# A change to a kernel

A Trainium2 kernel in raw Bass. Each change is traced through the code before it is run; then its result is given, and at the end why.

## The inputs

From the reference program:

~~~python
kernel_name = 'mk_audio_tower_d1_tok_audfeat1024_r4_abd26c'
~~~

The reference program's inputs, by name, type and shape:

~~~text
x: float32 [16, 2048, 64]
L0_tok_W: float32 [1024, 256]
L0_tok_b: float32 [256]
L0_tok_gamma: float32 [1024]
L0_tok_beta: float32 [1024]
L0_attn_W_q: float32 [512, 256]
L0_attn_W_k: float32 [512, 256]
L0_attn_W_v: float32 [256, 256]
L0_attn_W_alpha_w: float32 [512, 256]
L0_attn_W_alpha_b: float32 [512]
L0_attn_W_o: float32 [256, 256]
L0_ffn_w_red: float32 [256, 16]
L0_ffn_wg: float32 [8, 16]
L0_ffn_W1: float32 [8, 256, 512]
L0_ffn_b1: float32 [8, 512]
L0_ffn_W2: float32 [8, 512, 256]
L0_ffn_b2: float32 [8, 256]
~~~

## The kernel

This version passes the check below. Parts that the changes do not touch are left out, as marked.

~~~python
from contextlib import ExitStack
import numpy as np
import concourse.bass as bass
from concourse import mybir
F32 = mybir.dt.float32
F16 = mybir.dt.float16
I32 = mybir.dt.int32
U32 = mybir.dt.uint32
ALU = mybir.AluOpType
ACT = mybir.ActivationFunctionType
AX = mybir.AxisListType.X
P = 128
B, L, DIN = 16, 2048, 64
# ... lines 14 to 16 left out
NTOK = (L - PATCH) // STRIDE + 1
KG = GROUP // P
KC = 2 * KG
D = 256
DC = D // P
HEADS, DH = 8, 64
HD = HEADS * DH
E, FF = 8, 512
FC = FF // P
TILES = 2 * B
# ... lines 27 to 32 left out
MIXC = D + E
SLOTS = (B * NTOK + E * (P - 1)) // P
RING = 6
# ... lines 36 to 52 left out
        self.engine, self.sem, self.per = engine, sem, per
# ... lines 54 to 62 left out
def build(nc, x, tok_W, tok_b, tok_gamma, tok_beta, W_q, W_k, W_v, W_aw, W_ab, W_o,
          w_red, wg, W1, b1, W2, b2, out):
    with ExitStack() as ctx:
        def sb(name, shape, dt=F32):
            return ctx.enter_context(nc.sbuf_tensor(name, shape, dt))
        def sem(name):
            return ctx.enter_context(nc.semaphore(name))
# ... lines 70 to 73 left out
        banks = ctx.enter_context(nc.psum_tensor("banks", [P, 8, 512], F32))
        rows = sb("rows", [P, TILES, ROWT])
        vo = sb("vo", [P, TILES, MIXC])
        w1h = sb("w1h", [P, E * DC, FF], F16)
        w1l = sb("w1l", [P, E * DC, FF], F16)
# ... lines 79 to 83 left out
        ident = sb("ident", [P, P])
# ... lines 85 to 100 left out
        wtok_h = early[:, 0:1024].bitcast(F16).rearrange("p (k d) -> p k d", k=KC)
        wtok_l = early[:, 1024:2048].bitcast(F16).rearrange("p (k d) -> p k d", k=KC)
        gT_h = early[:, 2048:2562].bitcast(F16).rearrange("p (k g) -> p k g", k=KG)
        gT_l = early[:, 2562:3076].bitcast(F16).rearrange("p (k g) -> p k g", k=KG)
# ... lines 105 to 111 left out
        wqka_h = proj[:, 0:1536].bitcast(F16).rearrange("p (c o) -> p c o", c=DC)
        wqka_l = proj[:, 1536:3072].bitcast(F16).rearrange("p (c o) -> p c o", c=DC)
        wv_h = sb("wv_h", [P, DC, D], F16)
        wv_l = sb("wv_l", [P, DC, D], F16)
        wo_h = sb("wo_h", [P, DC, MIXC], F16)
        wo_l = sb("wo_l", [P, DC, MIXC], F16)
        xn = sb("xn", [P, 2, D])
        xnT_h = sb("xnT_h", [P, DC, 2 * P], F16)
        xnT_l = sb("xnT_l", [P, DC, 2 * P], F16)
        u = sb("u", [P, DC, 2 * P])
        vT_h = sb("vT_h", [P, DC, 2 * P], F16)
        vT_l = sb("vT_l", [P, DC, 2 * P], F16)
# ... lines 124 to 133 left out
        stage1 = sb("stage1", [P, 512])
# ... lines 135 to 142 left out
        for (lo, hi), home, slots_ in zip(GATE_ROWS, (early[:, 3076:4100], proj[:, 0:1024]),
# ... lines 144 to 146 left out
            gates.append(dict(n=n, a=home[0:n, 0:T], b=home[0:n, T:2 * T], m=home[0:n, 2 * T:3 * T + 1], slots=slots_[0:n],
                              b_turned=banks[0:n, 0, 0:T], a_turned=banks[0:n, 0, T:2 * T]))
# ... lines 149 to 159 left out
        def over(cols):
            nonlocal at
            at += cols
            assert at <= TILES * MIXC
            return flat[:, at - cols:at]
        lg = over(256).rearrange("p (t e) -> p t e", e=E)
        oh = over(128).bitcast(F16).rearrange("p (t e) -> p t e", e=E)
        t8 = over(256).rearrange("p (t e) -> p t e", e=E)
        cum = over(256).rearrange("p (t e) -> p t e", e=E)
        cmp8 = over(SLOTS * E).rearrange("p (i e) -> p i e", e=E)
        rt = over(32 * 4)
        mx, mw, sumexp, posf = (rt[:, 32 * i:32 * i + 32] for i in range(4))
        tiles8, magic8 = over(8), over(8)
        padded = over(10)[:, 0:E + 1]
        starts = over(10)[:, 0:E + 1]
        slotf = over(SLOTS)
        posd, magic = over(32), over(32)
        slot_of, place_of = (over(16).bitcast(F16) for _ in range(2))
        score = over(32)
        score_parts = over(32).bitcast(F16).rearrange("p (h t) -> p h t", h=2)
        in_slot = early[:, 4096:4096 + TILES * SLOTS // 2].bitcast(F16).rearrange("p (g i t) -> p g i t", g=B, t=2)
        carried = early[:, 1536:1536 + 3 * TILES * SLOTS // 2].bitcast(F16).rearrange("p (g v i t) -> p g v i t",
                                                                                     g=B, v=3, t=2)
        at_place = proj[:, 0:TILES * P // 2].bitcast(F16).rearrange("p (g j t) -> p g j t", g=B, t=2)
        found_ids = banks[:, 5, 0:SLOTS]
        found_scores = banks[:, 7, 0:2 * SLOTS].rearrange("p (v i) -> p v i", v=2)
        score_high, empty, slot_id = over(SLOTS), over(SLOTS), over(SLOTS)
        slot_score = over(SLOTS)
        gather_id = over(SLOTS).bitcast(I32)
        store_id = over(SLOTS).bitcast(I32)
# ... lines 190 to 205 stand in the diff
        ids16 = sb("ids16", [P, TILES], F16)
        rank_w = sb("rank_w", [P, E])
        rank_w16 = sb("rank_w16", [P, E], F16)
        slot_no = sb("slot_no", [P, SLOTS])
        slot_twice = sb("slot_twice", [P, SLOTS, 2], F16)
        ii = sb("ii", [P, 2 * P], I32)
        place_twice = sb("place_twice", [P, P, 2], F16)
        wred_sb = sb("wred_sb", [P, DC, 16])
# ... lines 214 to 221 left out
        router_T = wbd[0:16].rearrange("p k m -> p (k m)")[:, 0:D + E]
        names = """consts consts2 const_steps_p wload raw_in_0 raw_in_1 raw_in_2 raw_in_3 raw_in_4 misc_in tok_b_in gamma_in beta_in tok_w_in wsplit_hi wsplit_lo
            factors_done gamma_wide_ready beta_wide_ready bias_ready colsum_ready wfull_ready tokw_hi tokw_lo tokw_lo_v tok_bias_done
            router_in router_norm router_root router_steps router_prep router_t router_centre router_weights router_mm router_done out_mm out_hi out_lo
            x_in xt_ready xt_hi xt_evac gst_done gst_moved gst_steps patch_steps patch_ready patch_root tok_done h_done ln_steps var_ready rstd_ready xn_ready
            xnt_ready xhi_done xlo_done q_ready k_ready al_ready q_copied qk_done al_copied act_steps
            ln_done sp_steps sp_done vt_ready u_steps u_done vh_done vl_done vo_ready vo_copied
            w_in w_hi w_lo
# ... lines 230 to 237 stand in the diff
            return banks[:, i, 0:n]
        def apart(engine, value):
            if not isinstance(value, int):
                value = engine.snap(engine.to_reg(value))
            engine.wait_ge(s["consts"], 1)
            return value
        block = ctx.enter_context(nc.Block())
        @block.sync
        def _(sp_):
            def load_raw(m, w):
                rows_ = 4 if m < 3 else 2
                at = 4 * m if m < 3 else 12 + 2 * (m - 3)
                sp_.dma_start(raw[:, at:at + rows_, :], w.rearrange("(o p) c -> p o c", p=P)).then_inc(s[f"raw_in_{m}"], 16)
            def load_x(b):
                if not (isinstance(b, int) and b == 0):
                    sp_.wait_ge(s["xt_ready"], 2 * b)
                    sp_.wait_ge(s["gst_done"], b)
                sp_.dma_start(xg, x[b].rearrange("(j g r) c -> g j (r c)", j=2, r=STRIDE)).then_inc(s["x_in"], 16)
            def move_stats(b):
                sp_.wait_ge(s["gst_done"], b + 1)
                sp_.dma_start(gst_next[0:P - 1, :, :], gst[1:P, :, :]).then_inc(s["gst_moved"], 16)
                sp_.dma_start(gst_next[P - 1:P, 0, :], gst[0:1, 1, :]).then_inc(s["gst_moved"], 16)
            def load_expert_part(n):
                if not (isinstance(n, int) and n == 0):
                    sp_.wait_ge(s["w_lo"], 2 * n)
                sp_.dma_start(stage1[:], W1.rearrange("e (c p) f -> (e c) p f", p=P)[n]).then_inc(s["w_in"], 16)
                sp_.dma_start(stage2[:].rearrange("p (q d) -> p q d", q=2),
                              W2.rearrange("e (n q p) d -> (e n) p q d", q=2, p=P)[n]).then_inc(s["w_in"], 16)
            def load_factor(dst, factor):
                return sp_.dma_start(dst[:], factor.rearrange("(d t) -> d t", t=PATCH).unsqueeze(0)
                                     .to_broadcast([2, DIN, PATCH]))
            load_factor(gam_raw, tok_gamma).then_inc(s["gamma_in"], 16)
            sp_.dma_start(wraw[DIN:P], tok_W.rearrange("(d k t) o -> t d k o", k=KC, t=2)[1]).then_inc(s["tok_w_in"], 16)
            load_x(0)
            load_factor(bet_raw, tok_beta).then_inc(s["beta_in"], 16)
            sp_.dma_start(tok_b_wide[:], tok_b.partition_broadcast(P)).then_inc(s["tok_b_in"], 16)
# ... lines 274 to 278 left out
            sp_.dma_start(alpha_bias[:], W_ab.partition_broadcast(P)).then_inc(s["misc_in"], 16)
# ... lines 280 to 283 left out
            with sp_.Fori(3, B) as b:
# ... lines 285 to 289 left out
            def store_gates(n):
                lo, hi = GATE_ROWS[n]
                sp_.wait_ge(s["lam_slots_done"], n + 1)
                sp_.dma_start(lam_by_chunk.rearrange("c b h s -> (b h) c s")[lo:hi], gates[n]["slots"]).then_inc(s["lam_out"], 16)
                sp_.wait_ge(s["lam_done"], n + 1)
                sp_.dma_start(lam_by_head[lo:hi], gates[n]["a"]).then_inc(s["lam_out"], 16)
            store_gates(0)
            sp_.wait_ge(s["tok_done"], TILES)
            sp_.wait_ge(s["lam_out"], 32)
            def load_tile_decays(p, k, first=False):
                if not first:
                    sp_.wait_ge(s["lam_used"], 4 * p + k - 3)
                sp_.dma_start(lam_tile[:, k, :], lam_by_chunk[CT * (k % 2):CT * (k % 2) + CT, 2 * p + k // 2]
                              .rearrange("c h s -> c (h s)").unsqueeze(1).to_broadcast([CT, CH, HEADS * SPAN])
                              ).then_inc(s[f"lam_in_{k}"], 16)
            def load_head_decays(p, half, first=False):
                if not first:
                    sp_.wait_ge(s["q_done"], 2 * p + half - 1)
                sp_.dma_start(lam_head[:, half, :],
# ... lines 309 to 320 left out
            assert FIRST == 2 * 6
            for p in range(1, 4):
                load_decays(p)
            store_gates(1)
            for p in range(4, 6):
                load_decays(p)
            sp_.wait_ge(s["lam_out"], 64)
            for p in range(6, PAIRS):
# ... lines 329 to 341 stand in the diff
            pe.wait_ge(s["consts"], 1)
            def keep_busy(n):
                for _ in range(n):
                    mm(bank(6), w1h[:, 0, 0:P], w1h[:, 0, :], start=True, stop=True)
            def keep_warm(n):
                for _ in range(n):
                    mm(bank(6, P), ident[:], ident[:], start=True, stop=True)
            def column_sums():
                pe.wait_ge(s["gamma_wide_ready"], 1)
                pe.wait_ge(s["tok_w_in"], 32)
                for k in range(KC):
                    last = mm(bank(4, D), gamma_wide[:, k, :], wraw[:, k, :], start=(k == 0), stop=(k == KC - 1))
                last.then_inc(s["colsum_ready"], 1)
            def beta_row():
                pe.wait_ge(s["beta_wide_ready"], 1)
                for k in range(KC):
                    last = mm(bank(1, D), beta_wide[:, k, :], wraw[:, k, :], start=(k == 0), stop=(k == KC - 1))
                last.then_inc(s["bias_ready"], 1)
            def turn_weights(n):
                if n >= 3:
                    pe.wait_ge(s["wsplit_lo"], n - 2)
                if n < 6:
                    m, c = n // 2, n % 2
                    pe.wait_ge(s[f"raw_in_{m}"], 16)
                    for o in range(4):
                        last = tr(bank(5 + n % 3)[:, o * P:o * P + P], raw[:, 4 * m + o, c * P:c * P + P], ident[:])
                else:
                    m = n - 6
                    pe.wait_ge(s[f"raw_in_{3 + m}"], 16)
                    for c in range(DC):
                        for o in range(2):
                            last = tr(bank(5 + n % 3)[:, c * D + o * P:c * D + o * P + P],
                                      raw[:, 12 + 2 * m + o, c * P:c * P + P], ident[:])
                last.then_inc(s["wload"], 1)
            def transpose_router():
                pe.wait_ge(s["wfull_ready"], KC)
                pe.wait_ge(s["router_prep"], 1)
                for c in range(DC):
                    tr(banks[0:16, 4, c * P:c * P + P], wred_sb[:, c, :], ident[:])
                tr(banks[0:16, 4, D:D + E], wg_sb[:, :], ident[0:E, 0:E]).then_inc(s["router_t"], 1)
            def multiply_router():
                pe.wait_ge(s["router_weights"], 2)
                for c in range(DC):
                    last = mm(banks[:, 4, c * E:c * E + E], router_T[:, c * P:c * P + P], router_T[:, D:D + E],
                              start=True, stop=True)
                last.then_inc(s["router_mm"], 1)
            def multiply_out():
                pe.wait_ge(s["raw_in_4"], 16)
                pe.wait_ge(s["router_done"], 1)
                for o in range(DC):
                    for c in range(DC):
                        last = mm(banks[:, 4, o * E:o * E + E], raw[:, 14 + c, o * P:o * P + P], wrg[:, c, :],
                                  start=(c == 0), stop=(c == DC - 1))
                last.then_inc(s["out_mm"], 1)
            def transpose_x(b, j):
# ... lines 397 to 400 left out
                for k in range(KG):
                    last = tr(bank(0)[:, k * P:k * P + P], xg[:, j, k * P:k * P + P], ident[:])
                last.then_inc(s["xt_ready"], 1)
            def tokenise(b, j):
# ... lines 405 to 408 left out
                for half in range(2):
                    for k in range(KG):
# ... lines 411 to 417 left out
                        for x_, w in ((gT_h, wtok_h), (gT_h, wtok_l), (gT_l, wtok_h)):
                            last = mm(bank(2 + j, D), x_[:, k, at:at + P], w[:, KG * half + k, :],
                                      start=(half == 0 and k == 0 and x_ is gT_h and w is wtok_h),
                                      stop=(half == 1 and k == KG - 1 and x_ is gT_l))
                last.then_inc(s["tok_done"], 1)
            def transpose_xn(b):
                if not (isinstance(b, int) and b == 0):
                    pe.wait_ge(s["xlo_done"], b)
                for j in range(2):
                    pe.wait_ge(s["xn_ready"], 2 * b + j + 1)
                    for c in range(DC):
                        last = tr(bank(1)[:, c * D + j * P:c * D + j * P + P], xn[:, j, c * P:c * P + P], ident[:])
                last.then_inc(s["xnt_ready"], 1)
            def three(dst, pairs):
                n = 3 * len(pairs)
                i = 0
                for lh, ll, rh, rl in pairs:
                    for a, c in ((lh, rh), (lh, rl), (ll, rh)):
                        last = mm(dst, a, c, start=(i == 0), stop=(i == n - 1))
                        i += 1
                return last
            def project(b, j, first=False, between=None):
# ... lines 440 to 444 left out
                for m in ((1, 2, 0), (2, 0, 1))[j]:
# ... lines 446 to 454 left out
                    three(bank(4 + m), [(xnT_h[:, c, j * P:j * P + P], xnT_l[:, c, j * P:j * P + P],
                                         wqka_h[:, c, m * HD:m * HD + HD], wqka_l[:, c, m * HD:m * HD + HD])
                                        for c in range(DC)]).then_inc(s[rdy], 1)
            def project_v(b, first=False):
                if not first:
                    pe.wait_ge(s["u_done"], b)
                for o in range(DC):
                    last = three(bank(7)[:, o * D:o * D + D],
                                 [(wv_h[:, c, o * P:o * P + P], wv_l[:, c, o * P:o * P + P], xnT_h[:, c, :], xnT_l[:, c, :])
                                  for c in range(DC)])
                last.then_inc(s["vt_ready"], 1)
# ... lines 466 to 474 left out
            def project_out_last(j):
                pe.wait_ge(s["vl_done"], B)
                pe.wait_ge(s["u_done"], B)
                if j == 1:
                    pe.wait_ge(s["vo_copied"], TILES - 1)
                out_half(j, 7).then_inc(s["vo_ready"], 1)
            def turn_gates(n):
                lo, hi = GATE_ROWS[n]
                pe.wait_ge(s["sp_done"], 2 * FIRST if n == 0 else TILES)
                if n == 0:
                    pe.wait_ge(s["xt_evac"], TILES)
                else:
                    pe.wait_ge(s["gate_args"], 2)
                for k, sums in enumerate((bsum, asum)):
                    for j in range(2):
                        at = k * T + j * P
                        last = tr(banks[0:hi - lo, 0, at:at + P], sums[:, j, lo:hi], ident[:])
                last.then_inc(s["ba_ready"], 1)
# ... lines 493 to 534 left out
            def transpose_h(t):
                if t >= 2:
                    pe.wait_ge(s["ht_copied"], t - 1)
                for c in range(DC):
                    last = tr(bank((1, 5)[t % 2])[:, c * P:c * P + P], rows[:, t, 2 + c * P:2 + c * P + P], ident[:])
                last.then_inc(s["ht_ready"], 1)
            def hidden_logits(t):
                pe.wait_ge(s["ht_copied"], t + 1)
                for c in range(DC):
                    mm(bank(2 + t % 2)[:, D:MIXC], hT[:, t % 4, c * P:c * P + P], wrg[:, c, :], start=False, stop=False)
            pe.wait_ge(s["h_done"], TILES)
            pe.wait_ge(s["xlo_done"], B)
            transpose_h(0)
            pe.wait_ge(s["al_copied"], TILES)
            keep_busy(8)
            def chunk_end(p, k):
# ... lines 551 to 554 left out
                if p == PAIRS - 1 and k == 2:
                    pe.wait_ge(s["vo_copied"], TILES)
                last = mm(bank(4, MIXC), ends[:, k, :], vo[:, 4 * p + k, :], start=(k % 2 == 0), stop=(k % 2 == 1))
                if k % 2 == 1:
                    last.then_inc(s["l_ready"], 1)
            def mix(p, k):
                t = 4 * p + k
                n, j = 2 * p + k // 2, k % 2
                if not (isinstance(p, int) and t < 2):
                    pe.wait_ge(s["h2_done"], t - 1)
                pe.wait_ge(s["es_ready"], t + 1)
                mm(bank(2 + k % 2, MIXC), wbd[:, k, :], vo[:, t, :], start=True, stop=False)
# ... lines 567 to 570 left out
                mm(bank(2 + k % 2, MIXC), qst[:, n % 2, j * P:j * P + P], lst[:, n % 2, :],
                   start=False, stop=True).then_inc(s["out_ready"], 1)
            def pair(p, ahead=True):
                for k in range(4):
# ... lines 575 to 579 left out
                    if 4 * p + k + 2 < TILES:
# ... lines 581 to 584 left out
                        project_out_last(0)
                    if (p, k) == (1, 0):
                        project_out_last(1)
            pe.wait_ge(s["consts2"], 1)
            pe.wait_ge(s["qk_done"], TILES)
            transpose_h(1)
            pe.wait_ge(s["q_copied"], TILES)
            pe.wait_ge(s["vo_copied"], TILES - 2)
            for k in range(4):
# ... lines 594 to 599 stand in the diff
            mm(bank(1, 256), count_rows[:, 1, :], ohf, start=True, stop=True).then_inc(s["counts"], 1)
            mm(bank(0, 256), count_rows[:, 0, :], ohf, start=True, stop=True).then_inc(s["counts"], 1)
            keep_busy(30)
            def find(dst, v, n):
                for q in range(4):
                    if n == 1:
                        pe.wait_ge(s["places_ready"], q + 1)
                    for t in range(8 * q, 8 * q + 8):
                        last = mm(dst, at_place[:, t // 2, :, t % 2],
                                  carried[:, t // 2, v:v + n, :, t % 2].rearrange("p v i -> p (v i)"),
                                  start=(t == 0), stop=(t == TILES - 1))
                return last
            pe.wait_ge(s["carried_ready"], 1)
            find(found_ids, 0, 1).then_inc(s["found_ready"], 1)
            keep_busy(10)
            pe.wait_ge(s["carried_ready"], 3)
            find(banks[:, 7, 0:2 * SLOTS], 1, 2).then_inc(s["scores_found"], 1)
            def transpose_rows(i):
                pe.wait_ge(s["xd_ready"], i + 1)
                if i >= 1:
                    pe.wait_ge(s["xdl_done"], i)
                for c in range(DC):
                    last = tr(bank(2)[:, c * P:c * P + P], xnD[:, c * P:c * P + P], ident[:])
# ... lines 623 to 644 stand in the diff
                    pe.wait_ge(s["y_steps"], i - 1)
                for f in range(FC):
                    for a, w_ in ((gh, w2h), (gh, w2l), (gl, w2h)):
                        last = mm(bank(3 + 3 * w, D), a[:, w, f, :], w_[:, bass.ds(e * FC + f, 1), :].rearrange("p a b -> p (a b)"),
                                  start=(f == 0 and w_ is w2h and a is gh), stop=(f == FC - 1 and a is gl))
                last.then_inc(s["m2_ready"], 1)
            pe.wait_ge(s["experts_ready"], 1)
# ... lines 652 to 668 stand in the diff
            act.dma_start(wraw[0:DIN], tok_W.rearrange("(d k t) o -> t d k o", k=KC, t=2)[0]).then_inc(s["tok_w_in"], 16)
            act.dma_start(wg_sb[:], wg).then_inc(s["router_in"], 16)
            act.dma_start(wred_sb[:], w_red.rearrange("(c p) g -> p c g", p=P)).then_inc(s["router_in"], 16)
            act.preload_act_table_set("natural_log_exp_and_others")
            act.wait_ge(s["consts"], 1)
            def weights_hi(n):
                act.wait_ge(s["wload"], n + 1)
                src = bank(5 + n % 3)
# ... lines 677 to 679 left out
                else:
                    dst = (wv_h[:], wo_h[:, :, 0:D])[n - 6]
                    src = src.rearrange("p (c o) -> p c o", c=DC)
                af(dst, src, ACT.Copy, scale=WS).then_inc(s["wsplit_hi"], 1)
            def out_weights_hi():
                act.wait_ge(s["out_mm"], 1)
                af(wo_h[:, :, D:MIXC], banks[:, 4, 0:DC * E].rearrange("p (c e) -> p c e", c=DC), ACT.Copy,
                   scale=WS).then_inc(s["out_hi"], 1)
            def token_weights_hi(k):
                act.wait_ge(s["wfull_ready"], k + 1)
                af(wtok_h[:, k, :], wfull[:, k, :], ACT.Copy).then_inc(s["tokw_hi"], 1)
            steps = Steps(act, s["act_steps"], 2)
            def keep_xT(b, j):
# ... lines 693 to 695 left out
                af(gT_h[:, :, j * P:j * P + P], bank(0).rearrange("p (k g) -> p k g", k=KG), ACT.Copy,
                   scale=XS).then_inc(s["xt_hi"], 1)
            def split_xn(b):
# ... lines 699 to 701 left out
                af(xnT_h[:].rearrange("p c t -> p (c t)"), bank(1), ACT.Copy).then_inc(s["xhi_done"], 1)
            def copy_q(b, j, first=False):
# ... lines 704 to 706 left out
                af(q_sb, bank(4), ACT.Copy).then_inc(s["q_copied"], 1)
            def log_part(b, j, first=False):
# ... lines 709 to 713 left out
                steps.step(af(sp, al, ACT.Abs))
                steps.settle()
                steps.step(af(sp, sp, ACT.Exp, scale=-1.0))
                steps.settle()
                steps.end()
                af(sp, sp, ACT.Ln, bias=one_col[:]).then_inc(s["ln_done"], 1)
            def split_v(b):
# ... lines 721 to 723 left out
                af(vT_h[:].rearrange("p c t -> p (c t)"), u[:].rearrange("p c t -> p (c t)"), ACT.Identity,
                   bias=minus_veps[:]).then_inc(s["vh_done"], 1)
            def keep_vo_half(b, j, at):
                af(vo[:, bass.ds(2 * b + j, 1), :].rearrange("p t d -> p (t d)"), bank(at, MIXC), ACT.Copy,
# ... lines 728 to 737 left out
            def negate_gates(n):
                act.wait_ge(s["ba_ready"], n + 1)
                if n == 1:
                    act.wait_ge(s["al_ready"], TILES)
                af(gates[n]["a"], gates[n]["a_turned"], ACT.Copy, scale=-1.0).then_inc(s["gate_neg"], 1)
            def exp_gates(n):
                for i, name in enumerate(("a", "b")):
                    act.wait_ge(s["gate_args"], 2 * n + i + 1)
                    af(gates[n][name], gates[n][name], ACT.Exp).then_inc(s["gate_exp"], 1)
            def split_expert(n):
                act.wait_ge(s["w_in"], 32 * n + 32)
                af(w1h[:, n, :], stage1[:], ACT.Copy).then_inc(s["w_hi"], 1)
                af(w2h[:, bass.ds(2 * n, 2), :].rearrange("p q d -> p (q d)"), stage2[:], ACT.Copy).then_inc(s["w_hi"], 1)
# ... lines 751 to 791 left out
            def keep_ends(n, w):
# ... lines 793 to 795 left out
                af(lst[:, w, :], bank(4, MIXC), ACT.Copy).then_inc(s["l_copied"], 1)
            def keep_hT(t, w):
# ... lines 798 to 800 left out
                af(hT[:, w, :], bank((1, 5)[w % 2], D), ACT.Copy).then_inc(s["ht_copied"], 1)
            def store_rows(b, j):
                act.wait_ge(s["rstd2_ready"], 2 * b + j + 1)
                for start, stop in ((0, P),) if j == 0 else ((0, EVEN), (EVEN, NTOK - P)):
                    act.dma_start(token_rows[b, j * P + start:j * P + stop],
                                  rows[start:stop, bass.ds(2 * b + j, 1), 0:ROWC].rearrange("p a b -> p (a b)")
                                  ).then_inc(s["table_in"], 16)
# ... lines 808 to 840 left out
            for k in range(1, 4):
                keep_hT(TILES - 4 + k, k)
                if k < 3:
                    store_rows(B - 3, k - 1)
            store_rows(B - 2, 0)
            store_rows(B - 2, 1)
            store_rows(B - 1, 0)
            store_rows(B - 1, 1)
# ... lines 849 to 877 stand in the diff
            copy, reduce, scan = nc.vector.tensor_copy, nc.vector.tensor_reduce, nc.vector.tensor_tensor_scan
            def wide(ap, shape):
                return ap.unsqueeze(2).to_broadcast(shape)
            def repeated(ap, shape):
                return ap.unsqueeze(1).to_broadcast(shape)
            def weights_lo(n):
                dve.wait_ge(s["wsplit_hi"], n + 1)
                if n < 6:
# ... lines 886 to 889 left out
                src = bank(5 + n % 3) if n < 6 else bank(5 + n % 3).rearrange("p (c o) -> p c o", c=DC)
                stt(lo, src, WS, hi, ALU.mult, ALU.subtract).then_inc(s["wsplit_lo"], 1)
            def out_weights_lo():
                dve.wait_ge(s["out_hi"], 1)
                stt(wo_l[:, :, D:MIXC], banks[:, 4, 0:DC * E].rearrange("p (c e) -> p c e", c=DC), WS, wo_h[:, :, D:MIXC],
                    ALU.mult, ALU.subtract).then_inc(s["out_lo"], 1)
# ... lines 896 to 917 left out
            def token_weights_lo():
                for k in range(LOW_BY_POOL, KC):
                    dve.wait_ge(s["tokw_hi"], k + 1)
                    tt(wtok_l[:, k, :], wfull[:, k, :], wtok_h[:, k, :], ALU.subtract).then_inc(s["tokw_lo_v"], 1)
            def token_bias():
                dve.wait_ge(s["bias_ready"], 1)
                dve.wait_ge(s["tok_b_in"], 16)
                tt(tok_bias[:], bank(1, D), tok_b_wide[:], ALU.add).then_inc(s["tok_bias_done"], 1)
            prep = Steps(dve, s["router_steps"], 3)
            def router_norms():
                dve.wait_ge(s["router_in"], 32)
                prep.begin(0)
                prep.step(tt(wg_sq[:], wg_sb[:], wg_sb[:], ALU.mult))
# ... lines 931 to 940 left out
            def router_turned():
                dve.wait_ge(s["router_t"], 1)
                copy(router_T[:, D:D + E], banks[0:16, 4, D:D + E]).then_inc(s["router_weights"], 1)
                nc.vector.bn_stats(sm[0:16, 0:6], banks[0:16, 4, 0:D]).then_inc(s["router_centre"], 1)
# ... lines 945 to 947 left out
                ts(router_T[:, 0:D], banks[0:16, 4, 0:D], sm[0:16, 6:7], None,
                   ALU.subtract).then_inc(s["router_weights"], 1)
            def router_weights():
                dve.wait_ge(s["router_mm"], 1)
                copy(wrg[:].rearrange("p c e -> p (c e)"), banks[:, 4, 0:DC * E]).then_inc(s["router_done"], 1)
# ... lines 953 to 984 left out
            def patch_variance(b):
# ... lines 986 to 989 left out
                tt(patch_var, half_var, gap_sq, ALU.add).then_inc(s["patch_ready"], 1)
# ... lines 991 to 1011 left out
            def hidden_normal(b, j):
# ... lines 1013 to 1016 left out
                ts(xn[:, j, :], rows[:, bass.ds(t, 1), 2:ROWC].rearrange("p a b -> p (a b)"), ln_stats[:, j, 0:1],
                   ln_root[:, j, 1:2], ALU.subtract, ALU.mult).then_inc(s["xn_ready"], 1)
            def split_xT(b, j):
                dve.wait_ge(s["xt_hi"], 2 * b + j + 1)
                stt(gT_l[:, :, j * P:j * P + P], bank(0).rearrange("p (k g) -> p k g", k=KG), XS,
                    gT_h[:, :, j * P:j * P + P], ALU.mult, ALU.subtract).then_inc(s["xt_evac"], 1)
            def split_xn(b):
# ... lines 1024 to 1026 left out
                tt(xnT_l[:].rearrange("p c t -> p (c t)"), bank(1), xnT_h[:].rearrange("p c t -> p (c t)"),
                   ALU.subtract).then_inc(s["xlo_done"], 1)
# ... lines 1029 to 1063 left out
            def split_v(b):
# ... lines 1065 to 1068 left out
                stt(vT_l[:].rearrange("p c t -> p (c t)"), flat_u, V_EPS, vT_h[:].rearrange("p c t -> p (c t)"),
                    ALU.subtract, ALU.subtract).then_inc(s["vl_done"], 1)
            gsteps2 = Steps(dve, s["gate_steps"], 8)
            class Gates:
# ... lines 1073 to 1082 left out
                def arguments(self):
# ... lines 1084 to 1086 left out
                    tt(self.a, self.a, self.m[:, 1:T + 1], ALU.subtract).then_inc(s["gate_args"], 1)
                    tt(self.b, self.b_turned, self.m[:, 1:T + 1], ALU.subtract).then_inc(s["gate_args"], 1)
# ... lines 1089 to 1096 left out
                def decays(self):
# ... lines 1098 to 1102 left out
                    tt(self.a, self.a, self.b, ALU.mult).then_inc(s["lam_done"], 1)
# ... lines 1104 to 1273 left out
            def slot(p, k, left, between=None):
# ... lines 1275 to 1284 left out
                tt(row[:, 2:ROWT], bank(2 + k % 2, MIXC), row[:, 2:ROWT], ALU.add).then_inc(s["h2_done"], 1)
# ... lines 1286 to 1293 left out
                dve.wait_ge(s["h2_done"], apart(dve, t + 1))
# ... lines 1295 to 1313 left out
            T8 = [P, TILES, E]
            r = Steps(dve, s["r_steps"], 37)
            r.begin(0)
            dve.wait_ge(s["h2_done"], TILES)
            raw_lg = rows[:, :, ROWC:ROWT]
            reduce(mx, raw_lg, AX, ALU.max).then_inc(s["mx_done"], 1)
            r.step(nc.vector.memset(padded[:, 0:1], 0.0))
            dve.wait_ge(s["mx_done"], 1)
            r.step(tt(oh, raw_lg, wide(mx, T8), ALU.is_ge))
            r.settle()
            r.step(tt(oh, oh, repeated(rank_w16[:], T8), ALU.mult))
# ... lines 1325 to 1327 left out
            r.step(tt(mw, mw, valid[:], ALU.mult))
            r.settle()
            tt(oh, repeated(rank_w16[:], T8), wide(mw, T8), ALU.is_equal).then_inc(s["oh_ready"], 1)
            dve.wait_ge(s["counts"], 1)
            tot = bank(1, TILES * E).rearrange("p (t e) -> p t e", e=E)
# ... lines 1333 to 1335 left out
            r.step(ts(tiles8, cum[:, TILES - 1, :], 1.0 / P, (P - 1) / (2 * P), ALU.mult, ALU.add))
            dve.wait_ge(s["counts"], 2)
            r.step(tt(t8.rearrange("p t e -> p (t e)"), bank(0, TILES * E), cum.rearrange("p t e -> p (t e)"), ALU.add))
# ... lines 1339 to 1341 left out
            r.step(ts(padded[:, 1:E + 1], magic8, ROUND, float(P), ALU.subtract, ALU.mult))
# ... lines 1343 to 1345 left out
            r.step(tt(t8, t8, repeated(starts[:, 0:E], T8), ALU.add))
            r.settle()
            r.step(tt(t8, t8, oh, ALU.mult))
# ... lines 1349 to 1355 left out
            r.step(ts(slot_of, magic, ROUND, None, ALU.subtract))
# ... lines 1357 to 1360 left out
            TS = [P, B, SLOTS, 2]
            r.step(tt(in_slot, by_pairs(slot_of).unsqueeze(2).to_broadcast(TS),
                      slot_twice[:].unsqueeze(1).to_broadcast(TS), ALU.is_equal))
            r.settle()
            tt(carried[:, :, 0], in_slot, by_pairs(ids16[:]).unsqueeze(2).to_broadcast(TS),
               ALU.mult).then_inc(s["carried_ready"], 1)
            for q in range(4):
                four = slice(4 * q, 4 * q + 4)
                TP = [P, 4, P, 2]
                tt(at_place[:, four], by_pairs(place_of)[:, four].unsqueeze(2).to_broadcast(TP),
                   place_twice[:].unsqueeze(1).to_broadcast(TP), ALU.is_equal).then_inc(s["places_ready"], 1)
            dve.wait_ge(s["r_exp"], 1)
# ... lines 1373 to 1376 left out
            r.step(tt(score, score, valid[:], ALU.mult))
            dve.wait_ge(s["found_ready"], 1)
            ts(gather_id, found_ids, float(ID_MIDDLE), None, ALU.add).then_inc(s["route_ready"], 1)
# ... lines 1380 to 1382 left out
            r.step(tt(score_parts[:, 1], score, score_parts[:, 0], ALU.subtract))
            r.settle()
            for h in range(2):
                tt(carried[:, :, 1 + h], in_slot, by_pairs(score_parts[:, h]).unsqueeze(2).to_broadcast(TS),
                   ALU.mult).then_inc(s["carried_ready"], 1)
            S7 = [P, SLOTS, E - 1]
            r.step(tt(cmp8[:, :, 0:E - 1], wide(slot_no[:], S7), repeated(starts[:, 1:E], S7), ALU.is_ge))
# ... lines 1390 to 1392 left out
            copy(sloti, slotf).then_inc(s["experts_ready"], 1)
            def keep_scores():
                dve.wait_ge(s["scores_found"], 1)
# ... lines 1396 to 1398 left out
                r.step(tt(slot_score, found_scores[:, 1], score_high, ALU.add))
                r.settle()
                r.step(ts(empty, slot_score, 0.0, float(OUT_OF_RANGE + ID_MIDDLE), ALU.is_equal, ALU.mult))
                r.settle()
                r.end()
                tt(store_id, slot_id, empty, ALU.add).then_inc(s["slot_ids_ready"], 1)
            def norm_rows(i):
                g, w = divmod(i, RING)
                dve.wait_ge(s[f"row_in_{w}"], 16 * g + 16)
                if i >= 1:
# ... lines 1409 to 1434 stand in the diff
                    ALU.mult, ALU.add).then_inc(s["z_done"], 1)
            def finish(i):
                g, w = divmod(i, RING)
                dve.wait_ge(s["m2_ready"], i + 1)
                dve.wait_ge(s["z_done"], i + 1)
                if i >= RING:
                    dve.wait_ge(s[f"y_out_{w}"], 16 * g)
                stt(yo[:, w, :], bank(3 + 3 * (i % 2), D), slot_score[:, bass.ds(i, 1)], xr[:, w, 2:ROWC], ALU.mult,
# ... lines 1443 to 1466 stand in the diff
            g = nc.gpsimd
            ptt = g.tensor_tensor
            made = Steps(pool, s["const_steps_p"], 1000)
            made.begin(0)
            def clear(ap, value=0.0):
                made.step(g.memset(ap, value))
            def select(ap, pattern, base, cm, op, fill):
                made.settle()
# ... lines 1475 to 1477 left out
            clear(ident[:])
            select(ident[:], [[-1, P]], 0, 1, NE, 1.0)
# ... lines 1480 to 1517 left out
            for k in range(LOW_BY_POOL):
                pool.wait_ge(s["tokw_hi"], k + 1)
                ptt(wtok_l[:, k, :], wfull[:, k, :], wtok_h[:, k, :], ALU.subtract).then_inc(s["tokw_lo"], 1)
# ... lines 1521 to 1527 left out
            def expert_lo(n):
                pool.wait_ge(s["w_hi"], apart(pool, 2 * n + 1))
                ptt(w1l[:, n, :], stage1[:], w1h[:, n, :], ALU.subtract).then_inc(s["w_lo"], 1)
                pool.wait_ge(s["w_hi"], apart(pool, 2 * n + 2))
                two = lambda w: w[:, bass.ds(2 * n, 2), :].rearrange("p q d -> p (q d)")
                ptt(two(w2l), stage2[:], two(w2h), ALU.subtract).then_inc(s["w_lo"], 1)
# ... lines 1534 to 1545 left out
            made.step(g.iota(ii[:, 0:SLOTS], pattern=[[P, SLOTS]], base=0, channel_multiplier=0))
            made.settle()
            made.step(g.tensor_copy(slot_no[:], ii[:, 0:SLOTS]))
            made.settle()
            made.step(g.iota(ii[:, 0:2 * SLOTS], pattern=[[1, SLOTS], [0, 2]], base=0, channel_multiplier=0))
            made.settle()
            made.step(g.tensor_copy(slot_twice[:].rearrange("p i t -> p (i t)"), ii[:, 0:2 * SLOTS]))
# ... lines 1553 to 1558 left out
            made.step(g.iota(ii[:, 0:TILES], pattern=[[NTOK, B], [P, 2]], base=-ID_MIDDLE, channel_multiplier=1))
            made.settle()
            made.step(g.tensor_copy(ids[:], ii[:, 0:TILES]))
# ... lines 1562 to 1581 left out
            pool.wait_ge(s["mx_done"], 1)
            ptt(lg, rows[:, :, ROWC:ROWT], mx.unsqueeze(2).to_broadcast(T8), ALU.subtract).then_inc(s["lg_steps"], 1)
            pool.wait_ge(s["rstd2_ready"], TILES)
            pool.wait_ge(s["lg_steps"], 1)
            ptt(lg, lg, rows[:, :, 1:2].to_broadcast(T8), ALU.mult).then_inc(s["r_args"], 1)
            def load(i):
                pool.indirect_dma_start(xr[:, i % RING, :], None, token_rows.rearrange("b n c -> (b n) c"),
                                        bass.IndirectOffsetOnAxis(ap=gather_id[:, i:i + 1].bitcast(U32), axis=0),
                                        bounds_check=B * NTOK - 1, oob_is_err=False).then_inc(s[f"row_in_{i % RING}"], 16)
            def store(i):
                pool.indirect_dma_start(out_rows, bass.IndirectOffsetOnAxis(ap=store_id[:, i:i + 1].bitcast(U32), axis=0),
                                        yo[:, i % RING, :], None, bounds_check=B * NTOK - 1,
                                        oob_is_err=False).then_inc(s[f"y_out_{i % RING}"], 16)
            pool.wait_ge(s["table_in"], 16 * 3 * B)
            pool.wait_ge(s["route_ready"], 1)
            for i in range(RING):
                load(i)
            pool.wait_ge(s["slot_ids_ready"], 1)
# ... lines 1600 to 1624 left out
~~~

## The check

Each version is built for the chip and then run in the instruction-level simulator with its race detector on. The run must end, and the outputs must be finite and agree with the reference within bounds. A version can fail by a data race, a semaphore race, a deadlock, NaN or inf, wrong values, a read of memory that it has not written, or a refusal by the build. The simulator fills memory that was never written with NaN and refuses most reads of bytes that still belong to an earlier tile.

## Change 1, to the kernel above

~~~diff
--- before.py
+++ after.py
@@ -190,16 +190,16 @@
         sloti = over(SLOTS).bitcast(I32)
         xr = over(RING * ROWC).rearrange("p (w c) -> p w c", w=RING)
         xnD = over(D)
-        xh = over(D // 2).bitcast(F16).rearrange("p (c t) -> p c t", c=DC)
-        xl = over(D // 2).bitcast(F16).rearrange("p (c t) -> p c t", c=DC)
-        gel = over(FF)
+        xh = over(D).bitcast(F16).rearrange("p (w c t) -> p w c t", w=2, c=DC)
+        xl = over(D).bitcast(F16).rearrange("p (w c t) -> p w c t", w=2, c=DC)
+        b1_turned = over(E * FC)
         gh = over(FF).bitcast(F16).rearrange("p (w f t) -> p w f t", w=2, f=FC)
         gl = over(FF).bitcast(F16).rearrange("p (w f t) -> p w f t", w=2, f=FC)
         yo = proj[:, 0:RING * D].rearrange("p (w d) -> p w d", w=RING)
         flat_rows = rows[:].rearrange("p t c -> p (t c)")
-        b1_wide = flat_rows[:, 0:E * FF].rearrange("p (e f) -> p e f", e=E)
-        b2_wide = flat_rows[:, E * FF:E * (FF + D)].rearrange("p (e d) -> p e d", e=E)
-        pre = flat_rows[:, E * (FF + D):E * (FF + D) + 2 * FF].rearrange("p (w f) -> p w f", w=2)
+        b2_wide = flat_rows[:, 0:E * D].rearrange("p (e d) -> p e d", e=E)
+        gel = flat_rows[:, E * D:E * D + 2 * FF].rearrange("p (w f t) -> p w f t", w=2, f=FC)
+        b1_rows = stage1[0:E * FC, 0:P]
         valid = sb("valid", [P, TILES])
         zeros = sb("zeros", [P, TILES])
         ids = sb("ids", [P, TILES])
@@ -230,8 +230,8 @@
             ba_ready gate_steps gate_neg gate_exp gate_args lam_done lam_slots_done lam_out
             lam_in_0 lam_in_1 lam_in_2 lam_in_3 lam_used wsum_ready ends_ready es_ready l_ready l_copied out_ready h2_done h2_steps rstd2_ready
             ht_ready ht_copied lam_head_in_0 lam_head_in_1 q_done
-            r_steps r_args r_exp oh_ready counts route_ready slot_ids_ready experts_ready carried_ready places_ready found_ready scores_found mx_done lg_steps table_in biases_in
-            row_in_0 row_in_1 row_in_2 row_in_3 row_in_4 row_in_5 xd_ready xdt_ready xdh_done xdl_done m1_ready pre_done z_done gelu_done gt_ready gh_done g_done
+            r_steps r_args r_exp oh_ready counts route_ready slot_ids_ready experts_ready carried_ready places_ready found_ready scores_found mx_done lg_steps table_in b1_in b1_mm b1_kept b2_in
+            row_in_0 row_in_1 row_in_2 row_in_3 row_in_4 row_in_5 xd_ready xdt_ready xdh_done xdl_done m1_ready z_done gelu_done gh_done g_done
             m2_ready y_steps y_out_0 y_out_1 y_out_2 y_out_3 y_out_4 y_out_5""".split()
         s = {n: sem(n) for n in names}
         def bank(i, n=512):
@@ -329,13 +329,13 @@
                 load_decays(p)
             for half in range(2):
                 load_head_decays(PAIRS - 1, half)
+            sp_.wait_ge(s["w_lo"], 2 * B)
+            sp_.dma_start(b1_rows, b1.rearrange("e (f p) -> (e f) p", p=P)).then_inc(s["b1_in"], 16)
             sp_.wait_ge(s["table_in"], 16 * 3 * B)
             sp_.wait_ge(s["oh_ready"], 1)
             sp_.wait_ge(s["r_args"], 1)
-            sp_.dma_start(b1_wide.rearrange("p e f -> p (e f)"), b1.rearrange("e f -> (e f)").partition_broadcast(P)
-                          ).then_inc(s["biases_in"], 16)
             sp_.dma_start(b2_wide.rearrange("p e d -> p (e d)"), b2.rearrange("e d -> (e d)").partition_broadcast(P)
-                          ).then_inc(s["biases_in"], 16)
+                          ).then_inc(s["b2_in"], 16)
         @block.tensor
         def _(pe):
             mm, tr = nc.tensor.matmul, nc.tensor.transpose
@@ -594,6 +594,8 @@
                 chunk_end(0, k)
             for p in range(PAIRS):
                 pair(p, ahead=p < PAIRS - 1)
+            pe.wait_ge(s["b1_in"], 16)
+            tr(bank(4, E * FC), b1_rows, ident[0:E * FC, 0:E * FC]).then_inc(s["b1_mm"], 1)
             keep_busy(14)
             pe.wait_ge(s["oh_ready"], 1)
             ohf = oh.rearrange("p t e -> p (t e)")
@@ -623,22 +625,18 @@
                 last.then_inc(s["xdt_ready"], 1)
             def expert_of(i):
                 return pe.value_load(sloti[0:1, bass.ds(i, 1)], min_val=0, max_val=E - 1)
-            def up(i, e):
+            def up(i, v, e):
                 pe.wait_ge(s["xdl_done"], i + 1)
-                if i >= 1:
-                    pe.wait_ge(s["pre_done"], i)
-                for c in range(DC):
-                    for x_, w in ((xh, w1h), (xh, w1l), (xl, w1h)):
-                        last = mm(bank(0), x_[:, c, :], w[:, bass.ds(e * DC + c, 1), :].rearrange("p a b -> p (a b)"),
-                                  start=(c == 0 and w is w1h and x_ is xh), stop=(c == DC - 1 and x_ is xl))
-                last.then_inc(s["m1_ready"], 1)
-            def transpose_gelu(i, w):
-                pe.wait_ge(s["gelu_done"], i + 1)
                 if i >= 2:
-                    pe.wait_ge(s["g_done"], i - 1)
+                    pe.wait_ge(s["gelu_done"], FC * (i - 1))
                 for f in range(FC):
-                    last = tr(bank(4 + w)[:, f * P:f * P + P], gel[:, f * P:f * P + P], ident[:])
-                last.then_inc(s["gt_ready"], 1)
+                    for c in range(DC):
+                        for w, x_ in ((w1h, xh), (w1l, xh), (w1h, xl)):
+                            last = mm(banks[:, 4 * v + f // 2, f % 2 * P:f % 2 * P + P],
+                                      w[:, bass.ds(e * DC + c, 1), f * P:f * P + P].rearrange("p a b -> p (a b)"), x_[:, v, c, :],
+                                      start=(c == 0 and w is w1h and x_ is xh), stop=(c == DC - 1 and x_ is xl))
+                    if f % 2 == 1:
+                        last.then_inc(s["m1_ready"], 1)
             def down(i, w, e):
                 pe.wait_ge(s["g_done"], i + 1)
                 if i >= 2:
@@ -652,17 +650,13 @@
             transpose_rows(0)
             experts = {0: expert_of(0)}
             for i in range(SLOTS):
-                up(i, experts[i])
                 if i + 1 < SLOTS:
                     experts[i + 1] = expert_of(i + 1)
                     transpose_rows(i + 1)
+                up(i, i % 2, experts[i])
                 if i >= 1:
-                    transpose_gelu(i - 1, (i - 1) % 2)
-                if i >= 2:
-                    down(i - 2, i % 2, experts[i - 2])
-            transpose_gelu(SLOTS - 1, (SLOTS - 1) % 2)
-            for i in (SLOTS - 2, SLOTS - 1):
-                down(i, i % 2, experts[i])
+                    down(i - 1, (i - 1) % 2, experts[i - 1])
+            down(SLOTS - 1, (SLOTS - 1) % 2, experts[SLOTS - 1])
         @block.scalar
         def _(act):
             af = nc.scalar.activation
@@ -849,29 +843,40 @@
             act.wait_ge(s["r_args"], 1)
             af(lg.rearrange("p t e -> p (t e)"), lg.rearrange("p t e -> p (t e)"), ACT.Exp).then_inc(s["r_exp"], 1)
             act.preload_act_table_set("gelu_and_others")
-            def split_rows(i):
+            act.wait_ge(s["b1_mm"], 1)
+            act.wait_ge(s["h2_done"], TILES)
+            af(b1_turned, bank(4, E * FC), ACT.Copy).then_inc(s["b1_kept"], 1)
+            def split_rows(i, w):
                 act.wait_ge(s["xdt_ready"], i + 1)
-                if i >= 1:
-                    act.wait_ge(s["m1_ready"], i)
-                af(xh.rearrange("p c t -> p (c t)"), bank(2, D), ACT.Copy).then_inc(s["xdh_done"], 1)
-            def gelu(i, w):
-                act.wait_ge(s["pre_done"], i + 1)
-                if i >= 1:
-                    act.wait_ge(s["gt_ready"], i)
-                af(gel, pre[:, w, :], ACT.Gelu).then_inc(s["gelu_done"], 1)
+                if i >= 2:
+                    act.wait_ge(s["m1_ready"], 2 * i - 2)
+                af(xh[:, w].rearrange("p c t -> p (c t)"), bank(2, D), ACT.Copy).then_inc(s["xdh_done"], 1)
+            def expert_of(i):
+                return act.value_load(sloti[0:1, bass.ds(i, 1)], min_val=0, max_val=E - 1)
+            def gelu(i, w, e):
+                if i >= 2:
+                    act.wait_ge(s["g_done"], i - 1)
+                for f in range(FC):
+                    if f % 2 == 0:
+                        act.wait_ge(s["m1_ready"], 2 * i + f // 2 + 1)
+                    af(gel[:, w, f, :], banks[:, 4 * w + f // 2, f % 2 * P:f % 2 * P + P], ACT.Gelu,
+                       bias=b1_turned[:, bass.ds(e * FC + f, 1)]).then_inc(s["gelu_done"], 1)
             def split_gelu(i, w):
-                act.wait_ge(s["gt_ready"], i + 1)
+                act.wait_ge(s["gelu_done"], FC * i + FC)
                 if i >= 2:
                     act.wait_ge(s["m2_ready"], i - 1)
-                af(gh[:, w].rearrange("p f t -> p (f t)"), bank(4 + w), ACT.Copy).then_inc(s["gh_done"], 1)
-            split_rows(0)
+                af(gh[:, w].rearrange("p f t -> p (f t)"), gel[:, w].rearrange("p f t -> p (f t)"),
+                   ACT.Copy).then_inc(s["gh_done"], 1)
+            split_rows(0, 0)
+            act.wait_ge(s["experts_ready"], 1)
+            act.wait_ge(s["b1_kept"], 1)
+            act.wait_ge(s["table_in"], 16 * 3 * B)
             for i in range(SLOTS):
+                e = expert_of(i)
                 if i + 1 < SLOTS:
-                    split_rows(i + 1)
-                if i >= 1:
-                    split_gelu(i - 1, (i - 1) % 2)
-                gelu(i, i % 2)
-            split_gelu(SLOTS - 1, (SLOTS - 1) % 2)
+                    split_rows(i + 1, (i + 1) % 2)
+                gelu(i, i % 2, e)
+                split_gelu(i, i % 2)
         @block.vector
         def _(dve):
             tt, ts, stt = nc.vector.tensor_tensor, nc.vector.tensor_scalar, nc.vector.scalar_tensor_tensor
@@ -1409,26 +1414,20 @@
                     dve.wait_ge(s["xdt_ready"], i)
                 ts(xnD, xr[:, w, 2:ROWC], xr[:, w, 0:1], xr[:, w, 1:2], ALU.subtract,
                    ALU.mult).then_inc(s["xd_ready"], 1)
-            def split_rows(i):
+            def split_rows(i, w):
                 dve.wait_ge(s["xdh_done"], i + 1)
-                if i >= 1:
-                    dve.wait_ge(s["m1_ready"], i)
-                tt(xl.rearrange("p c t -> p (c t)"), bank(2, D), xh.rearrange("p c t -> p (c t)"),
+                if i >= 2:
+                    dve.wait_ge(s["m1_ready"], 2 * i - 2)
+                tt(xl[:, w].rearrange("p c t -> p (c t)"), bank(2, D), xh[:, w].rearrange("p c t -> p (c t)"),
                    ALU.subtract).then_inc(s["xdl_done"], 1)
             def split_gelu(i, w):
                 dve.wait_ge(s["gh_done"], i + 1)
                 if i >= 2:
                     dve.wait_ge(s["m2_ready"], i - 1)
-                tt(gl[:, w].rearrange("p f t -> p (f t)"), bank(4 + w), gh[:, w].rearrange("p f t -> p (f t)"),
-                   ALU.subtract).then_inc(s["g_done"], 1)
+                tt(gl[:, w].rearrange("p f t -> p (f t)"), gel[:, w].rearrange("p f t -> p (f t)"),
+                   gh[:, w].rearrange("p f t -> p (f t)"), ALU.subtract).then_inc(s["g_done"], 1)
             def expert_of(i):
                 return dve.value_load(sloti[0:1, bass.ds(i, 1)], min_val=0, max_val=E - 1)
-            def add_bias(i, w, e):
-                dve.wait_ge(s["m1_ready"], i + 1)
-                if i >= 2:
-                    dve.wait_ge(s["gelu_done"], i - 1)
-                tt(pre[:, w, :], bank(0), b1_wide[:, bass.ds(e, 1), :].rearrange("p a b -> p (a b)"),
-                   ALU.add).then_inc(s["pre_done"], 1)
             def scaled_bias(i, w, e):
                 row = xr[:, w, 2:ROWC]
                 stt(row, b2_wide[:, bass.ds(e, 1), :].rearrange("p a b -> p (a b)"), slot_score[:, bass.ds(i, 1)], row,
@@ -1443,24 +1442,20 @@
                     ALU.add).then_inc(s["y_steps"], 1)
             dve.wait_ge(s["experts_ready"], 1)
             norm_rows(0)
-            split_rows(0)
+            split_rows(0, 0)
             norm_rows(1)
             keep_scores()
-            dve.wait_ge(s["biases_in"], 32)
+            dve.wait_ge(s["b2_in"], 16)
             for i in range(SLOTS):
                 e = expert_of(i)
-                add_bias(i, i % 2, e)
                 if i + 1 < SLOTS:
-                    split_rows(i + 1)
-                scaled_bias(i, i % RING, e)
-                if i >= 1:
-                    split_gelu(i - 1, (i - 1) % 2)
+                    split_rows(i + 1, (i + 1) % 2)
                 if i + 2 < SLOTS:
                     norm_rows(i + 2)
-                if i >= 2:
-                    finish(i - 2)
-            split_gelu(SLOTS - 1, (SLOTS - 1) % 2)
-            finish(SLOTS - 2)
+                scaled_bias(i, i % RING, e)
+                split_gelu(i, i % 2)
+                if i >= 1:
+                    finish(i - 1)
             finish(SLOTS - 1)
         @block.gpsimd
         def _(pool):
~~~

### Trace

1. The hunks in order.
 - Scratch: `xh`, `xl` gain a `w` axis of 2. `b1_turned` (32 columns) takes the place of `gel` in `over`. `b1_wide` and `pre` go; `b2_wide` moves to `flat_rows` 0:2048 and `gel` to 2048:3072. `b1_rows` views `stage1[0:32, 0:128]`.
 - Names: `biases_in`, `pre_done`, `gt_ready` go; `b1_in`, `b1_mm`, `b1_kept`, `b2_in` come.
 - Sync: b1 loads into `stage1` after `w_lo` 2*B; b2 increments `b2_in`.
 - Tensor: b1 is transposed into bank 4. `up` makes hidden-by-token blocks in banks 4v and 4v+1. `transpose_gelu` goes and the loop is reordered.
 - Scalar: bias copy, two-buffer `split_rows`, `gelu` from PSUM with a per-partition bias, `split_gelu` from SBUF.
 - Vector: `add_bias` goes, `split_gelu` reads `gel`, loop reordered.

2. Does the space hold? `to_broadcast([2, DIN, PATCH])` with KC = 8 blocks of 128 is consistent with PATCH 16, STRIDE 8, hence NTOK 255 and SLOTS (4080+1016)//128 = 39. The `over` total grows by 128+128+32-512, so it shrinks by 224 columns. `xh` is 256 fp32 = 512 fp16 = 2·2·128. `gel` ends at column 3072, below the old end of 7168. Shapes fit.

3. Is the arithmetic the same? `b1.rearrange("e (f p) -> (e f) p")` puts b1[e, 128f+p] at row 4e+f. `tr(bank(4, E * FC), b1_rows, ident[0:32, 0:32])` turns [32,128] into [128,32], so column `e * FC + f` holds that block's bias per partition. In `up` the stationary operand is w1[d, f-block] and the moving one is x[d, token]. Per the Trainium skill's TensorE page the product is lhsT.T @ rhs, so the output is [hidden, token]. Bias per partition is then right, and ACTIVATE computes func(in + bias). `down` uses `a[:, w, f, :]` as [hidden, token], which `gh` and `gl` now hold directly. No scale is lost: `w1h` and `xh` are plain copies.

4. Accumulation: for each f, the start flag falls on c=0, (w1h, xh), the first of six matmuls, and stop on c=1, xl, the last. Does f=1's start spoil f=0 in the same bank? The Trainium skill's PSUM page says `first_mm` clears bits over the bank, not data; group f=0 is finished and never accumulated again. Closed.

5. Bank collisions. `m1_ready` is raised at f=1 and f=3, so it reaches 2i+1 and 2i+2. ScalarE waits `2 * i + f // 2 + 1` at f=0 and f=2: it reads bank 4v only when both blocks are in, while TensorE writes bank 4v+1. Reuse: `up(2)` waits `gelu_done` 4, all of gelu(0); `up(38)` waits 148 = gelu(36). Bank 2 holds transposed rows, banks 3 and 6 the down outputs, disjoint from 0, 1, 4, 5.

6. First uses. Banks 0 and 1 held the counts; VectorE read them and settled long before `experts_ready`. Bank 5 held `found_ids`; its first read raises `route_ready`, which leads through the gather, `row_in` and `xd_ready` to TensorE, and its last, in `keep_scores`, precedes VectorE's `split_rows(1)`, whose `xdl_done` 2 `up(1)` waits for. Bank 4 holds b1; ScalarE waits `b1_kept` before the loop's `split_rows(1)`, and `up(1)` waits `xdl_done` 2, which follows it. Before that, bank 4 was read by `keep_ends`, raising `l_copied`. Lines 567 to 570 before the mix that reads `lst` are left out, so that wait cannot be quoted. The mix needs the copied `lst[15]`, and the transpose follows it on TensorE.

7. `stage1` reuse: part n raises `w_lo` twice, the first after reading `stage1`, each after ScalarE's `w_hi`. 16 parts give 32 = `2 * B`, so all printed readers are finished. Parts are issued earlier on the same sync queue, so the wait cannot block its own supplier. TensorE waits `b1_in` only after all pairs, and the preceding head decays need `q_done` from inside those pairs. No cycle.

8. `b1_turned` lies in `vo`'s bytes if `flat` views `vo`, as the bound `TILES * MIXC` suggests. ScalarE waits `b1_mm` and `h2_done` TILES, past every printed `mix` and `chunk_end`. It also waits `b1_kept` before reading its own write.

9. `gel` lies in `rows`. Who may still read those? Row stores: `table_in` 16*3*B, the full count. Pool's logits read: `r_args`. VectorE's maximum and `is_ge`: settled before `experts_ready`. ScalarE waits on all three. The b2 DMA fills columns 0:2048 only.

10. Rings. `split_rows(2, 0)` waits `m1_ready` 2, which is up(0) complete; at i=38 it waits 74 = up(36). VectorE's read of the old `xh` is covered by `xdt_ready` i+1, since `transpose_rows(i)` waits `xdl_done` i. `gelu(2)` waits `g_done` 1, so VectorE's `split_gelu(0)` has read both `gel` and `gh` slot 0; ScalarE's own earlier read raised `gh_done`, which VectorE waited for. `gh` and `gl` also wait `m2_ready` i-1, i.e. down(i-2). All covered.

11. Deadlock by hand. TensorE: T(0), T(1), up(0); T(2), up(1), down(0); T(3), up(2), down(1). T(1) needs xd 2 (VectorE, before the loop) and xdl 1. T(2) needs xd 3 from `norm_rows(2)`, trip 0, which needs xdt 2; xdl 2 needs ScalarE's `split_rows(1)` before gelu(0). down(0) needs g_done 1, from gelu(0) after up(0). T(3) needs xd 4 from VectorE trip 1, placed before `split_gelu(1)` and `finish(0)`. Middle: down(20) needs `y_steps` 19, finish(18), VectorE trip 19. Last: down(38) follows up(38); it needs g_done 39 and y_steps 37 from finish(36) in trip 37. finish(37) in trip 38 needs m2 38 from down(37), issued in TensorE's trip 38 after up(38), whose inputs are done. The chain advances. The gather refill at lines 1600 to 1624 is left out; `finish` now comes earlier relative to `norm_rows`, which cannot starve it by the printed order.

12. Legality. ScalarE now runs `value_load` and takes a `bias` at a register-held offset; TensorE takes a register-held stationary operand. The bias is a [128,1] fp32 pointer in SBUF and PSUM input is allowed. The Trainium skill does not forbid these, nor does it state register offsets for them expressly, so a residual build risk remains. `value_load` follows `experts_ready`. ScalarE's `Copy` sits in every table set.

13. Leftover names: no printed line uses `pre_done`, `gt_ready` or `biases_in` after the change.

14. The riskiest new access is ScalarE's write of `gel` over `rows`, closed by `act.wait_ge(s["table_in"], 16 * 3 * B)` with `experts_ready` and `r_args`. Next is the register-offset bias, which nothing printed refutes. No fault is found; the forecast is a pass.

Verdict before the run: it passes the check (chance of passing: 81 in 100).

### Result

The version passed the check. It also gave the right result on a Trainium2 chip.

## Why change 1 passed

A near version failed with a data race:

~~~text
PsumBankConflict: PSUM bank conflict (core 0): Activation READ(banks) and the earlier PE WRITE(banks) both use PSUM bank 0, partitions 0-31, and nothing orders them: the earlier instruction is PE instruction #2370 and engine Activation is only synchronized with PE instructions through #2364.
Prior Instruction I-1612 :  PE Matmult out=[dt.float32@banks_set+128:[[4096, 128], [1, 128]]] in=[dt.float16@vo_set+7936:[[16896, 128], [1, 128]], dt.float16@w1h_set:R[PE_tmp_1606][[8192, 128], [1, 128]]] start_tensor_calc=False stop_tensor_calc=True tile_size=(128, 128) tile_position=(0, 0)  update:S[m1_ready]++1
[cut]
~~~

From that version to this one:

~~~diff
--- before.py
+++ after.py
@@ -633,8 +633,9 @@
                     for c in range(DC):
                         for w, x_ in ((w1h, xh), (w1l, xh), (w1h, xl)):
-                            last = mm(bank(v)[:, f * P:f * P + P],
+                            last = mm(banks[:, 4 * v + f // 2, f % 2 * P:f % 2 * P + P],
                                       w[:, bass.ds(e * DC + c, 1), f * P:f * P + P].rearrange("p a b -> p (a b)"), x_[:, v, c, :],
                                       start=(c == 0 and w is w1h and x_ is xh), stop=(c == DC - 1 and x_ is xl))
-                    last.then_inc(s["m1_ready"], 1)
+                    if f % 2 == 1:
+                        last.then_inc(s["m1_ready"], 1)
             def down(i, w, e):
                 pe.wait_ge(s["g_done"], i + 1)
@@ -849,5 +850,5 @@
                 act.wait_ge(s["xdt_ready"], i + 1)
                 if i >= 2:
-                    act.wait_ge(s["m1_ready"], FC * (i - 1))
+                    act.wait_ge(s["m1_ready"], 2 * i - 2)
                 af(xh[:, w].rearrange("p c t -> p (c t)"), bank(2, D), ACT.Copy).then_inc(s["xdh_done"], 1)
             def expert_of(i):
@@ -857,6 +858,7 @@
                     act.wait_ge(s["g_done"], i - 1)
                 for f in range(FC):
-                    act.wait_ge(s["m1_ready"], FC * i + f + 1)
-                    af(gel[:, w, f, :], bank(w)[:, f * P:f * P + P], ACT.Gelu,
+                    if f % 2 == 0:
+                        act.wait_ge(s["m1_ready"], 2 * i + f // 2 + 1)
+                    af(gel[:, w, f, :], banks[:, 4 * w + f // 2, f % 2 * P:f % 2 * P + P], ACT.Gelu,
                        bias=b1_turned[:, bass.ds(e * FC + f, 1)]).then_inc(s["gelu_done"], 1)
             def split_gelu(i, w):
@@ -1416,5 +1418,5 @@
                 dve.wait_ge(s["xdh_done"], i + 1)
                 if i >= 2:
-                    dve.wait_ge(s["m1_ready"], FC * (i - 1))
+                    dve.wait_ge(s["m1_ready"], 2 * i - 2)
                 tt(xl[:, w].rearrange("p c t -> p (c t)"), bank(2, D), xh[:, w].rearrange("p c t -> p (c t)"),
                    ALU.subtract).then_inc(s["xdl_done"], 1)
~~~

The place most easily broken is the hand-over of the hidden blocks from TensorE to ScalarE while `up` is still running. The output goes to `banks[:, 4 * v + f // 2, f % 2 * P:f % 2 * P + P]`, so blocks 0 and 1 share bank 4v and blocks 2 and 3 share bank 4v+1. `m1_ready` rises only under `if f % 2 == 1`, when a bank is complete, and ScalarE waits for `2 * i + f // 2 + 1` before its first read of that bank. It therefore reads bank 4v while TensorE fills bank 4v+1. Reuse is held by `pe.wait_ge(s["gelu_done"], FC * (i - 1))`.

The near version put all four blocks in `bank(v)` and raised `m1_ready` after each one. ScalarE's read of one block then met TensorE's write of a later block in the same bank. The message shows this: bank 0, a 128-column output at `banks_set+128`, `update:S[m1_ready]++1`, and Activation synchronised with PE only through #2364, six instructions before #2370, the length of one block's group.

The deciding rule is a skill page's, and the message enforces it: two engines may not touch one PSUM bank and 32-partition quadrant at once, even at disjoint columns. The near version was not run on a chip.

The trace in hindsight. Step 5 decided it: it found that ScalarE "reads bank 4v only when both blocks are in, while TensorE writes bank 4v+1", and recounted correctly `up(2)` waiting for 4, `up(38)` for 148. Step 10's 74 for `split_rows(38)` is also right (2·38-2).

The result settles step 12's doubt about the register-offset bias and operands: the build accepted them, and the chip run gave the right result. It also bears out step 11's chain.

Step 6 rested partly on left-out lines 567 to 570, step 11 on 1600 to 1624, and step 8 on the unprinted definition of `flat`; the first two were said openly, the third by "if".

To carry over. When a change lets one engine read parts of a matmul result before the whole is finished, check that each ready signal covers a whole PSUM bank and that later matmuls write another bank or 32-partition quadrant, or that they wait for the read first; disjoint columns are not enough.
